# A change to a kernel

A Trainium2 kernel in raw Bass. Each change is traced through the code before it is run; then its result is given, and at the end why.

## The inputs

From the reference program:

~~~python
kernel_name = 'mk_gnn_resnorm_d4_gnn_r32_54eb95'
~~~

The reference program's inputs, by name, type and shape:

~~~text
x: float32 [3125, 128]
src: int32 [100000]
dst: int32 [100000]
edge_type_8: int32 [100000]
edge_weight: float32 [100000]
L1_gnn_W: float32 [128, 128]
L1_gnn_att: float32 [4, 64]
L2_gnn_W_neigh: float32 [128, 128]
L2_gnn_W_self: float32 [128, 128]
L2_gnn_b_self: float32 [128]
L3_gnn_W_rel: float32 [8, 128, 128]
L3_gnn_W_self_w: float32 [128, 128]
L3_gnn_W_self_b: float32 [128]
~~~

## The kernel

This version passes the check below. Parts that the changes do not touch are left out, as marked.

~~~python
from contextlib import ExitStack
import concourse.bass as bass
from concourse import mybir
F32, BF16 = mybir.dt.float32, mybir.dt.bfloat16
I32, U32, U16, I16 = mybir.dt.int32, mybir.dt.uint32, mybir.dt.uint16, mybir.dt.int16
ALU, ACT, AX = mybir.AluOpType, mybir.ActivationFunctionType, mybir.AxisListType
ds = bass.ds
P = 128
NODES, D, EDGES, HEADS, CH, TOPK, TYPES = 3125, 128, 100000, 4, 32, 8, 8
TILES = -(-NODES // P)
NP = TILES * P
FULL, REST = NODES // P, NODES % P
CHUNKS = 3
GE = CHUNKS * P
# ... lines 15 to 19 left out
KEYS = TILES * WIN
OFF = 20000.0
EPS = 1e-5
PARTS = 3
class Steps:
    def __init__(self, eng, sem):
        self.eng, self.sem, self.base, self.n = eng, sem, 0, 0
    def __call__(self, ins, tick=None):
        ins.then_inc(self.sem, 1)
        self.n += 1
        self.eng.wait_ge(self.sem, self.base + self.n)
        if tick is not None:
            self.eng.sem_inc(tick, 1)
    def enter(self, i, per):
        self.start, self.per = self.base + self.n, per
        self.base, self.n = self.start + i * per, 0
    def leave(self, count):
        assert self.n == self.per, (self.n, self.per)
        self.base, self.n = self.start + count * self.per, 0
class Graph:
# ... lines 40 to 44 left out
        self.identb = sb("identb", [P, P], BF16)
# ... lines 46 to 48 left out
    def phase(self):
        ctx = ExitStack()
        self.sems = []
        ctx.callback(self.clear, self.sems)
        return ctx
    def clear(self, sems):
        for sem in sems:
# ... lines 56 to 58 left out
    def sem(self, ctx, name):
        self.names += 1
        self.sems.append(ctx.enter_context(self.nc.semaphore(f"{name}_{self.names}")))
        return self.sems[-1]
    def sbuf(self, ctx, name, shape, dt):
        self.names += 1
        return ctx.enter_context(self.nc.sbuf_tensor(f"{name}_{self.names}", shape, dt))
    def psum(self, ctx, name, shape, dt):
        self.names += 1
        return ctx.enter_context(self.nc.psum_tensor(f"{name}_{self.names}", shape, dt))
def load_edges(eng, dram, tile, sem):
    whole, full = EDGES // GE, EDGES // GE // P
    for t in range(full):
        eng.dma_start(tile[:, t, :], dram[t * P * GE:(t + 1) * P * GE].rearrange("(g e) -> g e", e=GE)).then_inc(sem, 16)
    eng.dma_start(tile[0:whole - full * P, full, :],
                  dram[full * P * GE:whole * GE].rearrange("(g e) -> g e", e=GE)).then_inc(sem, 16)
    eng.dma_start(tile[whole - full * P:whole - full * P + 1, full, 0:EDGES - whole * GE],
                  dram[whole * GE:EDGES].rearrange("(g e) -> g e", g=1)).then_inc(sem, 16)
def constants(g):
    nc = g.nc
    with g.phase() as ctx:
        zeroed, made = g.sem(ctx, "zeroed"), g.sem(ctx, "made")
        block = ctx.enter_context(nc.Block())
        @block.gpsimd
        def _(pool):
            pool.memset(g.ident[:, :], 0.0).then_inc(zeroed, 1)
            pool.memset(g.identb[:, :], 0.0).then_inc(zeroed, 1)
            pool.wait_ge(zeroed, 2)
            for m in (g.ident, g.identb):
                pool.affine_select(out=m[:, :], in_=m[:, :], compare_op=ALU.not_equal, fill=1.0, base=0,
                                   pattern=[[-1, P]], channel_multiplier=1).then_inc(made, 1)
            pool.wait_ge(made, 2)
def window_bases(g):
    nc = g.nc
    with g.phase() as ctx:
# ... lines 94 to 98 left out
        ones = g.sbuf(ctx, "ones", [P, 1], F32)
        total = g.psum(ctx, "total", [1, 1], F32)
        filled, loaded, counted = g.sem(ctx, "filled"), g.sem(ctx, "loaded"), g.sem(ctx, "counted")
        vec = g.sem(ctx, "vec")
        block = ctx.enter_context(nc.Block())
        @block.sync
        def _(sp):
            sp.wait_ge(filled, 1)
            load_edges(sp, g.dst, dst_i, loaded)
# ... lines 108 to 127 left out
        def _(pe):
            pe.wait_ge(vec, 10)
            nc.tensor.matmul(total[:, :], over[:, :], ones[:, :], start=True, stop=True).then_inc(counted, 1)
# ... lines 131 to 136 left out
def group_keys(g, sel):
    nc = g.nc
    with g.phase() as ctx:
        raw, val = {}, {}
# ... lines 141 to 154 left out
        turned, copied = g.sem(ctx, "turned"), g.sem(ctx, "copied")
# ... lines 156 to 160 left out
        block = ctx.enter_context(nc.Block())
        @block.gpsimd
        def _(pool):
            pool.iota(g.keys_row[:, :], [[1, 512]], base=0, channel_multiplier=0).then_inc(counted, 1)
            pool.wait_ge(counted, 1)
        @block.sync
        def _(sp):
            sp.wait_ge(filled, len(raw))
            for name in raw:
                load_edges(sp, dram[name], raw[name], loaded)
        @block.vector
        def _(dve):
# ... lines 173 to 201 left out
            for n, (kind, t) in enumerate(jobs):
                dve.wait_ge(turned, n + 1)
                rows = min(GROUPS - P * t, P)
                nc.vector.tensor_copy(
                    sel[kind][:, P * t:P * t + rows, :],
                    ps[n % 2][:, :].rearrange("p (c g) -> p g c", g=P)[:, 0:rows, :]).then_inc(copied, 1)
            dve.wait_ge(copied, len(jobs))
        @block.tensor
        def _(pe):
            for t in range(GT):
                ins = nc.tensor.transpose(base_ps[:, t * P:(t + 1) * P], g.base[:, t:t + 1], g.ident[:, :])
            ins.then_inc(based, 1)
            n_vec = 6 + GT + ("source" in sel) + 2 * ("typed" in sel) + 5 * ("low" in sel)
            pe.wait_ge(vec, n_vec)
            for n, (kind, t) in enumerate(jobs):
                if n >= 2:
                    pe.wait_ge(copied, n - 1)
                for c in range(CHUNKS):
                    ins = nc.tensor.transpose(ps[n % 2][:, c * P:(c + 1) * P],
                                              val[kind][:, t, c * P:(c + 1) * P], g.ident[:, :])
                ins.then_inc(turned, 1)
def add_edges(g, adj, low, key):
    nc = g.nc
    UN = 3
    with g.phase() as ctx:
        hot_key = g.sbuf(ctx, "hot_key", [P, UN, CHUNKS, KEYS], BF16)
        hot_low = g.sbuf(ctx, "hot_low", [P, UN, CHUNKS, P], BF16)
        count = [g.psum(ctx, "count", [P, KEYS], F32) for _ in range(UN)]
        hots_made, counted, put = g.sem(ctx, "hots_made"), g.sem(ctx, "counted"), g.sem(ctx, "put")
        block = ctx.enter_context(nc.Block())
        @block.vector
        def _(dve):
            dve.sem_inc(counted, UN)
            with dve.Fori(0, GROUPS // UN) as i:
                for b in range(UN):
                    dve.wait_ge(counted, i * UN + b + 1)
                    for c in range(CHUNKS):
                        nc.vector.tensor_scalar(hot_key[:, b, c, :], g.keys_row[:, 0:KEYS],
                                                key[:, ds(i * UN + b, 1), c], None, ALU.is_equal)
                        ins = nc.vector.tensor_scalar(hot_low[:, b, c, :], g.keys_row[:, 0:P],
                                                      low[:, ds(i * UN + b, 1), c], None, ALU.is_equal)
                    ins.then_inc(hots_made, 1)
        @block.tensor
        def _(pe):
            pe.sem_inc(put, UN)
            with pe.Fori(0, GROUPS // UN) as i:
                for b in range(UN):
                    base = nc.tensor.value_load(g.base_row[0:1, ds(i * UN + b, 1)], min_val=0, max_val=NP - WIN)
                    pe.wait_ge(hots_made, i * UN + b + 1)
                    pe.wait_ge(put, i * UN + b + 1)
                    for c in range(CHUNKS):
                        nc.tensor.matmul(count[b][:, :], hot_low[:, b, c, :], hot_key[:, b, c, :],
                                         start=(c == 0), stop=False)
                    pe.wait_ge(put, i * UN + b + UN)
                    nc.tensor.matmul(count[b][:, :], g.identb[:, :], adj[:, :, ds(base, WIN)],
                                     start=False, stop=True).then_inc(counted, 1)
        @block.scalar
        def _(act):
            nc.scalar.preload_act_table(ACT.Copy)
            with act.Fori(0, GROUPS // UN) as i:
                for b in range(UN):
                    base = nc.scalar.value_load(g.base_row[0:1, ds(i * UN + b, 1)], min_val=0, max_val=NP - WIN)
                    act.wait_ge(counted, i * UN + b + UN + 1)
                    nc.scalar.copy(adj[:, :, ds(base, WIN)], count[b][:, :].rearrange("p (t w) -> p t w", w=WIN))\
                      .then_inc(put, 1)
def in_windows(g, work):
    nc = g.nc
    flag = nc.values_load(g.wide[0:1, 0:1], min_val=0, max_val=1)
    with nc.If(flag):
        with nc.Fori(0, WINDOWS):
            with g.phase() as ctx:
                moved = g.sem(ctx, "moved")
                block = ctx.enter_context(nc.Block())
                @block.vector
                def _(dve):
                    nc.vector.tensor_copy(g.base[:, :], g.next_base[:, :]).then_inc(moved, 1)
                    dve.wait_ge(moved, 1)
                    nc.vector.tensor_scalar(g.next_base[:, :], g.next_base[:, :], float(WIN), None,
                                            ALU.add).then_inc(moved, 1)
                    dve.wait_ge(moved, 2)
# ... lines 282 to 363 stand in the diff
    step(nc.vector.tensor_copy(parts(1), rest))
    return nc.vector.tensor_tensor(parts(2), rest, parts(1), ALU.subtract)
class Norm:
    def __init__(self, g, ctx):
        self.nc = g.nc
        self.stats = g.sbuf(ctx, "stats", [P, 6], F32)
        self.mv = g.sbuf(ctx, "mean_var", [P, 2], F32)
        self.eps = g.sbuf(ctx, "eps", [P, 1], F32)
        self.dev = g.sbuf(ctx, "deviation", [P, 1], F32)
        self.inv = g.sbuf(ctx, "inverse", [P, 1], F32)
# ... lines 374 to 377 left out
    def vector(self, dve, step, out, value, n):
# ... lines 379 to 381 left out
        dve.wait_ge(self.dev_ready, n)
        step(nc.vector.reciprocal(self.inv[:, :], self.dev[:, :]))
        return nc.vector.tensor_scalar(out, value, self.mv[:, 0:1], self.inv[:, :], ALU.subtract, ALU.mult)
    def scalar(self, act, n):
        act.wait_ge(self.var_ready, n)
        self.nc.scalar.activation(self.dev[:, :], self.mv[:, 1:2], ACT.Sqrt,
                                  bias=self.eps[:, :]).then_inc(self.dev_ready, 1)
# ... lines 389 to 395 stand in the diff
    with g.phase() as ctx:
        h = [g.sbuf(ctx, "hop_parts", [P, TILES, PW], BF16) for _ in range(2)]
        xin = h[1][:, :, :].rearrange("p t d -> p (t d)").bitcast(F32)[:, 0:TILES * D].rearrange(
            "p (t d) -> p t d", d=D)
        s1 = g.sbuf(ctx, "scale", [P, TILES], F32)
# ... lines 401 to 406 stand in the diff
        acc = [g.psum(ctx, "acc", [P, PW], F32) for _ in range(UN)]
        cleared, loaded, vec, root = g.sem(ctx, "cleared"), g.sem(ctx, "loaded"), g.sem(ctx, "vec"), g.sem(ctx, "root")
        parts_ready, summed, drained = g.sem(ctx, "parts_ready"), g.sem(ctx, "summed"), g.sem(ctx, "drained")
# ... lines 410 to 416 stand in the diff
            sp.wait_ge(cleared, 1)
            load_rows(sp, x, xin, loaded)
            sp.wait_ge(xt_clear, 1)
            for t in range(TILES):
                rows = min(NODES - t * P, P)
                if t >= 2:
                    sp.wait_ge(xt_used, t - 1)
                if t == FULL:
                    sp.wait_ge(xt_clear, 2)
                sp.dma_start(xt[0:rows, t % 2, :], x[t * P:t * P + rows, :]).then_inc(xt_ready[t % 2], 16)
# ... lines 427 to 433 stand in the diff
                        for k in range(TILES):
                            ins = nc.tensor.matmul(acc[b][:, :], adj[:, k, ds((i * UN + b) * P, P)],
                                                   h[hop % 2][:, k, :], start=(k == 0), stop=(k == TILES - 1))
                        ins.then_inc(summed, 1)
        @block.scalar
# ... lines 439 to 444 stand in the diff
                    act.wait_ge(res_ready, t)
                    act.dma_start(x1[(t - 1) * P:t * P, :], res[:, (t - 1) % 2, :]).then_inc(stored[(t - 1) % 2], 16)
            act.wait_ge(res_ready, TILES)
            act.dma_start(x1[(TILES - 1) * P:TILES * P, :], res[:, (TILES - 1) % 2, :])\
               .then_inc(stored[(TILES - 1) % 2], 16)
            act.wait_ge(stored[0], 16 * (TILES - TILES // 2))
            act.wait_ge(stored[1], 16 * (TILES // 2))
        @block.vector
        def _(dve):
            step = Steps(dve, vec)
            dve.sem_inc(drained, UN)
            nc.vector.memset(h[1][:, :, :].rearrange("p t d -> p (t d)").bitcast(U32)[:, FULL * D:TILES * D], 0)\
              .then_inc(cleared, 1)
            norm.start(step)
            step(nc.vector.memset(xt[:, :, :], 0.0))
            dve.sem_inc(xt_clear, 1)
            dve.wait_ge(root, 1)
# ... lines 462 to 474 stand in the diff
                ins = nc.vector.tensor_reduce(val[:, :], acc[b][:, :].rearrange("p (j d) -> p d j", j=PARTS),
                                              AX.X, ALU.add)
                ins.then_inc(drained, 1)
                dve.wait_ge(drained, n + UN + 1)
            for hop in range(HOPS - 1):
                with dve.Fori(0, TILES // UN) as i:
                    step.enter(i, 4 * UN)
                    for b in range(UN):
                        t = i * UN + b
                        total(hop, i, b)
# ... lines 485 to 491 stand in the diff
                    dve.wait_ge(xt_ready[t % 2], 16 * (t // 2))
                    step(nc.vector.memset(xt[:, t % 2, :], 0.0))
                    dve.sem_inc(xt_clear, 1)
                total(HOPS - 1, t // UN, t % UN)
                dve.wait_ge(xt_ready[t % 2], 16 * (t // 2 + 1))
                ins = nc.vector.scalar_tensor_tensor(val[:, :], val[:, :], s1[:, t:t + 1], xt[:, t % 2, :],
                                                     ALU.mult, ALU.add)
                ins.then_inc(xt_used, 1)
# ... lines 500 to 502 left out
                norm.vector(dve, step, res[:, t % 2, :], val[:, :], t + 1).then_inc(res_ready, 1)
                dve.wait_ge(res_ready, t + 1)
ROW = CH + 1
class Attention:
    def __init__(self, g, ctx):
        dram = lambda name, shape: g.nc.dram_tensor(name, shape, F32, kind="Internal").ap()
        self.table = [dram(f"head_rows_{h}", [NP, ROW]) for h in range(HEADS)]
        self.scores = dram("neighbour_scores", [HEADS, NP])
        self.own = g.sbuf(ctx, "own_scores", [P, TILES, HEADS], F32)
        self.theirs = g.sbuf(ctx, "their_scores", [P, TILES, HEADS], F32)
def project(g, att, x1, w, a):
    nc = g.nc
    S = 2 * HEADS
    with g.phase() as ctx:
        wt = g.sbuf(ctx, "w", [P, D], F32)
        w_turned = g.sbuf(ctx, "w_turned", [P, D], F32)
        a_diag = g.sbuf(ctx, "a_diag", [P, S], F32)
        wa = g.sbuf(ctx, "wa", [P, S], F32)
        xt = g.sbuf(ctx, "x_tile", [P, 2, D], F32)
        x_turned = g.sbuf(ctx, "x_turned", [P, D], F32)
        rows = g.sbuf(ctx, "rows", [P, TILES, HEADS, ROW], F32)
        s_row = g.sbuf(ctx, "s_row", [S, NP], F32)
        ps_x, ps_h = g.psum(ctx, "ps_x", [P, D], F32), g.psum(ctx, "ps_h", [P, D], F32)
        ps_s, ps_c = g.psum(ctx, "ps_s", [S, P], F32), g.psum(ctx, "ps_c", [P, S], F32)
# ... lines 527 to 532 left out
        block = ctx.enter_context(nc.Block())
        @block.sync
        def _(sp):
# ... lines 536 to 542 left out
            for t in range(TILES):
                if t >= 2:
                    sp.wait_ge(x_ps, t - 1)
                sp.dma_start(xt[:, t % 2, :], x1[t * P:(t + 1) * P, :]).then_inc(loaded[t % 2], 16)
# ... lines 547 to 577 left out
        def _(act):
            for t in range(TILES):
                act.wait_ge(s_ps, t + 1)
                nc.scalar.copy(s_row[:, t * P:(t + 1) * P], ps_s[:, :]).then_inc(s_sb, 1)
                act.wait_ge(h_ps, t + 1)
                nc.scalar.copy(rows[:, t, :, 0:CH], ps_h[:, :].rearrange("p (h c) -> p h c", h=HEADS)).then_inc(h_sb, 1)
# ... lines 584 to 599 left out
def rank(g, att, code):
    nc = g.nc
    HALF = [(0, 13), (13, TILES)]
    with g.phase() as ctx:
# ... lines 604 to 606 left out
        ones = g.sbuf(ctx, "ones", [P, P], BF16)
        banks = [g.psum(ctx, "rank", [P, 512], F32) for _ in range(7)]
        made, loaded = g.sem(ctx, "made"), g.sem(ctx, "loaded")
        compared, summed, coded, diag = g.sem(ctx, "compared"), g.sem(ctx, "summed"), g.sem(ctx, "coded"), g.sem(ctx, "diag")
        read = g.sem(ctx, "read")
        block = ctx.enter_context(nc.Block())
        @block.gpsimd
        def _(pool):
            pool.memset(later[:, :], 1.0).then_inc(made, 1)
            pool.memset(ones[:, :], 1.0).then_inc(made, 1)
            pool.wait_ge(made, 2)
            pool.affine_select(out=later[:, :], in_=later[:, :], compare_op=ALU.is_gt, fill=0.0, base=0,
                               pattern=[[-1, P]], channel_multiplier=1).then_inc(made, 1)
        @block.sync
        def _(sp):
            for h in range(HEADS):
                if h >= 1:
                    sp.wait_ge(read, h)
                sp.dma_start(score[:, :], att.scores[h:h + 1, :].broadcast_to([P, NP])).then_inc(loaded, 16)
# ... lines 626 to 633 left out
        def _(dve):
            dve.wait_ge(made, 3)
            n = nd = 0
            for h in range(HEADS):
                dve.wait_ge(loaded, 16 * (h + 1))
                for lo, hi in HALF:
                    for t in range(TILES):
                        if n >= 2:
                            dve.wait_ge(summed, n - 1)
                        buf, s = below[:, n % 2, :], att.theirs[:, t, h:h + 1]
                        left, right = min(max(t, lo), hi), min(max(t + 1, lo), hi)
                        if left > lo:
                            ins = nc.vector.tensor_scalar(buf[:, 0:(left - lo) * P], score[:, lo * P:left * P],
                                                          s, None, ALU.is_ge)
                        if hi > right:
                            ins = nc.vector.tensor_scalar(buf[:, (right - lo) * P:(hi - lo) * P],
                                                          score[:, right * P:hi * P], s, None, ALU.is_gt)
                        if left < right:
# ... lines 652 to 656 left out
                            ins = nc.vector.scalar_tensor_tensor(out, own, s, out, ALU.is_gt, ALU.max)
                        ins.then_inc(compared, 1)
                        n += 1
                dve.wait_ge(compared, n)
                dve.sem_inc(read, 1)
        @block.tensor
        def _(pe):
            pe.wait_ge(made, 3)
            n = 0
            for h in range(HEADS):
                for k, (lo, hi) in enumerate(HALF):
                    if h >= 1:
                        pe.wait_ge(coded, 2 * (h - 1) + k + 1)
                    for t in range(TILES):
                        pe.wait_ge(compared, n + 1)
                        for bank, a, b in spans(lo, hi):
                            ins = nc.tensor.matmul(banks[bank][:, 0:b - a], ones[:, :],
                                                   below[:, n % 2, a - lo * P:b - lo * P],
                                                   start=(t == 0), stop=(t == TILES - 1))
                        ins.then_inc(summed, 1)
                        n += 1
        @block.scalar
        def _(act):
            for h in range(HEADS):
                for k, (lo, hi) in enumerate(HALF):
                    act.wait_ge(summed, (2 * h + k + 1) * TILES)
                    for bank, a, b in spans(lo, hi):
                        ins = nc.scalar.activation(code[:, h, a:b], banks[bank][:, 0:b - a], ACT.Copy,
                                                   bias=15.0, scale=16.0)
                    ins.then_inc(coded, 1)
            act.wait_ge(coded, 2 * HEADS)
def attend(g, att, adj, code, x1, x2):
    nc = g.nc
    HK = HEADS * TOPK
    BANK = 1024
    with g.phase() as ctx:
# ... lines 693 to 707 left out
        vec, turned, masked, keyed = (g.sem(ctx, n) for n in ("vec", "turned", "masked", "keyed"))
# ... lines 709 to 713 left out
        block = ctx.enter_context(nc.Block())
        def over_tiles(eng, body, step=None, per=0):
# ... lines 716 to 724 left out
        def _(pe):
            def tile(q, b):
                pe.wait_ge(masked, q + 1)
                for k in range(TILES):
                    ins = nc.tensor.transpose(edges[b][:, k * P:(k + 1) * P],
                                              adj[:, k, ds(q * P, P)], g.identb[:, :])
                ins.then_inc(turned, 1)
            over_tiles(pe, tile)
        @block.gpsimd
        def _(pool):
            def tile(q, b):
                pool.wait_ge(used, q + 1)
                for h in range(HEADS):
                    pool.wait_ge(found, q * HEADS + h + 1)
                    pool.sem_inc(pool_tick, 1)
                    for k in range(TOPK):
                        j = h * TOPK + k
                        pool.indirect_dma_start(rows[:, b, j, :], None, att.table[h],
                                                bass.IndirectOffsetOnAxis(ap=where[:, b, j:j + 1], axis=0))\
                            .then_inc(gathered[b], 16)
            over_tiles(pool, tile)
        @block.sync
        def _(sp):
            with sp.Fori(0, TILES) as t:
                sp.wait_ge(x_used, t + 1)
                sp.dma_start(xt[:, :], x1[ds(t * P, P), :]).then_inc(x_ready, 16)
                sp.wait_ge(res_ready, t + 1)
                sp.dma_start(x2[ds(t * P, P), :], res[:, :]).then_inc(stored, 16)
            sp.wait_ge(stored, 16 * TILES + 16)
        @block.scalar
        def _(act):
            with act.Fori(0, TILES) as t:
                act.wait_ge(e_ready, t + 1)
                nc.scalar.activation(ez[:, :], e[:, :], ACT.Exp).then_inc(ez_ready, 1)
                act.wait_ge(neg_ready, t + 1)
                nc.scalar.activation(neg[:, :], neg[:, :], ACT.Exp).then_inc(elu_ready, 1)
                norm.scalar(act, t + 1)
        @block.vector
        def _(dve):
            step = Steps(dve, vec)
            dve.sem_inc(masked, 2)
            dve.sem_inc(used, 2)
            dve.sem_inc(x_used, 1)
            dve.sem_inc(stored, 16)
# ... lines 769 to 772 left out
            def search(q, b):
                dve.wait_ge(turned, q + 1)
# ... lines 775 to 784 left out
            def combine(q, b, uses):
# ... lines 786 to 808 left out
                nc.vector.tensor_reduce(o[:, :].rearrange("p (h c) -> p h c", h=HEADS),
                                        rows[:, b, :, 0:CH].rearrange("p (h k) c -> p h c k", k=TOPK),
                                        AX.X, ALU.add).then_inc(used, 1)
# ... lines 812 to 816 left out
                nc.vector.scalar_tensor_tensor(o[:, :], o[:, :], -1.0, xt[:, :], ALU.add, ALU.add).then_inc(x_used, 1)
# ... lines 818 to 831 left out
def gather_sum(g, cols, key, x, acc, width, weight=None):
    nc = g.nc
    RING, UN = 9, 3
    with g.phase() as ctx:
# ... lines 836 to 839 left out
        staged, hot_made, summed, added = (g.sem(ctx, n) for n in ("staged", "hot_made", "summed", "added"))
        tick = g.sem(ctx, "tick")
        gathered = [g.sem(ctx, "gathered") for _ in range(RING)]
        block = ctx.enter_context(nc.Block())
        @block.scalar
        def _(act):
            nc.scalar.preload_act_table(ACT.Copy)
            with act.Fori(0, GROUPS // RING) as i:
                for b in range(RING):
                    act.wait_ge(summed, i * RING + b + 1)
                    nc.scalar.copy(spot[:, b, :], cols["source"][:, ds(i * RING + b, 1), :]).then_inc(staged, 1)
        @block.gpsimd
        def _(pool):
            with pool.Fori(0, GROUPS // RING) as i:
                for b in range(RING):
                    pool.wait_ge(staged, i * RING + b + 1)
                    pool.sem_inc(tick, 1)
                    for c in range(CHUNKS):
                        pool.indirect_dma_start(rows[:, b, c, :], None, x,
                                                bass.IndirectOffsetOnAxis(ap=spot[:, b, c:c + 1], axis=0))\
                            .then_inc(gathered[b], 16)
        @block.vector
        def _(dve):
            dve.sem_inc(summed, RING)
            dve.sem_inc(added, UN)
            with dve.Fori(0, GROUPS // UN) as i:
                def make(b):
                    dve.wait_ge(summed, i * UN + b + 1 + RING - UN)
                    for c in range(CHUNKS):
                        at = cols[key][:, ds(i * UN + b, 1), c]
                        if weight:
                            ins = nc.vector.tensor_scalar(hot[:, b, c, :], g.keys_row[:, 0:width], at,
                                                          cols[weight][:, ds(i * UN + b, 1), c],
                                                          ALU.is_equal, ALU.mult)
                        else:
                            ins = nc.vector.tensor_scalar(hot[:, b, c, :], g.keys_row[:, 0:width], at, None,
                                                          ALU.is_equal)
                    ins.then_inc(hot_made, 1)
                def add(b):
                    base = nc.vector.value_load(g.base_row[0:1, ds(i * UN + b, 1)], min_val=0, max_val=NP - WIN)
                    dve.wait_ge(summed, i * UN + b + RING + 1)
                    dve.wait_ge(added, i * UN + b + UN)
                    nc.vector.tensor_tensor(acc[:, :, ds(base, WIN)], acc[:, :, ds(base, WIN)],
                                            sums[b][:, :].rearrange("p (r w) -> p r w", w=WIN),
                                            ALU.add).then_inc(added, 1)
# ... lines 885 to 890 left out
        def _(pe):
            with pe.Fori(0, GROUPS // RING) as i:
                for b in range(RING):
                    pe.wait_ge(hot_made, i * RING + b + 1)
                    pe.wait_ge(added, i * RING + b + 1)
                    pe.wait_ge(gathered[b], i * (16 * CHUNKS) + 16 * CHUNKS)
                    for c in range(CHUNKS):
                        ins = nc.tensor.matmul(sums[b % UN][:, :], rows[:, b, c, :], hot[:, b % UN, c, :],
                                               start=(c == 0), stop=(c == CHUNKS - 1))
                    ins.then_inc(summed, 1)
def combine_layer(g, acc, w_agg, w_self, self_turned, bias, x, out, in_deg):
    nc = g.nc
    R = w_agg.shape[0]
    with g.phase() as ctx:
# ... lines 905 to 908 left out
        ones = g.sbuf(ctx, "ones", [1, P], F32)
        inv = g.sbuf(ctx, "inverse_degree", [P, TILES], F32)
        xt = g.sbuf(ctx, "x_tile", [P, 2, D], F32)
        x_turned = g.sbuf(ctx, "x_turned", [P, 2, D], F32)
        part = g.sbuf(ctx, "part", [P, D], F32)
        val = g.sbuf(ctx, "val", [P, D], F32)
# ... lines 915 to 922 left out
        x_ps, x_sb, summed, part_made, used, res_ready = (
            g.sem(ctx, n) for n in ("x_ps", "x_sb", "summed", "part_made", "used", "res_ready"))
        block = ctx.enter_context(nc.Block())
# ... lines 926 to 944 left out
        def _(pe):
# ... lines 946 to 950 left out
            for t in range(TILES):
# ... lines 952 to 961 left out
                nc.tensor.matmul(ps_s[b][:, :], ones[:, :], brow[:, :], start=True, stop=False)
                pe.wait_ge(x_sb, t + 1)
                nc.tensor.matmul(ps_s[b][:, :], x_turned[:, b, :], ws[:, :], start=False, stop=True)\
                  .then_inc(summed, 1)
        @block.scalar
        def _(act):
            for t in range(TILES):
                act.wait_ge(summed, t + 1)
                if t >= 1:
                    act.wait_ge(used, t)
                if in_deg is None:
                    nc.scalar.copy(part[:, :], ps_a[t % 2][:, :]).then_inc(part_made, 1)
                else:
                    nc.scalar.activation(part[:, :], ps_a[t % 2][:, :], ACT.Copy, scale=inv[:, t:t + 1])\
                      .then_inc(part_made, 1)
                norm.scalar(act, t + 1)
        @block.vector
        def _(dve):
            step = Steps(dve, vec)
# ... lines 981 to 987 stand in the diff
                dve.wait_ge(w_ps, 1)
                nc.vector.tensor_copy(ws[:, :], ps_x[:, :]).then_inc(w_sb, 1)
            else:
                nc.vector.tensor_copy(ws[:, :], ws_in[:, :]).then_inc(w_sb, 1)
            for t in range(TILES):
                b = t % 2
                dve.wait_ge(x_ps, t + 1)
                if t >= 2:
                    dve.wait_ge(summed, t - 1)
                nc.vector.tensor_copy(x_turned[:, b, :], ps_x[:, :]).then_inc(x_sb, 1)
                dve.wait_ge(part_made, t + 1)
                step(nc.vector.tensor_tensor(val[:, :], part[:, :], ps_s[b][:, :], ALU.add))
                if in_deg is None:
                    ins = nc.vector.tensor_tensor(val[:, :], val[:, :], xt[:, b, :], ALU.add)
                else:
                    ins = nc.vector.scalar_tensor_tensor(val[:, :], val[:, :], 0.0, xt[:, b, :], ALU.max, ALU.add)
                ins.then_inc(used, 1)
# ... lines 1005 to 1007 left out
                norm.vector(dve, step, res[:, b, :], val[:, :], t + 1).then_inc(res_ready, 1)
                dve.wait_ge(res_ready, t + 1)
def clear_tiles(g, tiles):
    nc = g.nc
    with g.phase() as ctx:
        zeroed = g.sem(ctx, "zeroed")
        block = ctx.enter_context(nc.Block())
        @block.vector
        def _(dve):
            for t in tiles:
                nc.vector.memset(t, 0).then_inc(zeroed, 1)
            dve.wait_ge(zeroed, len(tiles))
def gather_layer(g, kinds, key, width, weight, x, out, w_agg, w_self, self_turned, bias, in_deg):
    with ExitStack() as ctx:
        acc = g.sbuf(ctx, "acc", [P, width // WIN, NP], F32)
        clear_tiles(g, [acc[:, :, :].bitcast(U32), g.next_base[:, :].bitcast(U32)])
        def work():
            with ExitStack() as inner:
                cols = edge_columns(g, inner, kinds)
                gather_sum(g, cols, key, x, acc, width, weight)
        in_windows(g, work)
        combine_layer(g, acc, w_agg, w_self, self_turned, bias, x, out, in_deg)
def gnn(nc, x, src, dst, edge_type, edge_weight, att_w, att_a, w_neigh, w_self, b_self, w_rel, w_root, b_root, out):
    hidden = [nc.dram_tensor(f"x{n}", [NP, D], F32, kind="Internal").ap() for n in (1, 2, 3)]
    with ExitStack() as ctx:
        g = Graph(nc, ctx, src, dst, edge_type, edge_weight)
        out_deg, in_deg = g.sbuf(ctx, "out_deg", [P, TILES], F32), g.sbuf(ctx, "in_deg", [P, TILES], F32)
        constants(g)
        window_bases(g)
        with ExitStack() as mid:
            adj = g.sbuf(mid, "adj", [P, TILES, NP], BF16)
            clear_tiles(g, [adj[:, :, :].bitcast(U32)])
            def work():
                with ExitStack() as inner:
# ... lines 1042 to 1051 stand in the diff
            rank(g, att, code)
            attend(g, att, adj, code, hidden[0], hidden[1])
        gather_layer(g, ("place", "weight", "source"), "place", WIN, "weight", hidden[1], hidden[2],
                     w_neigh.rearrange("(r i) o -> r i o", r=1), w_self, False, b_self, None)
        gather_layer(g, ("typed", "source"), "typed", TYPES * WIN, None, hidden[2], out,
                     w_rel, w_root, True, b_root, in_deg[:, :])
_INS = ['x', 'src', 'dst', 'edge_type_8', 'edge_weight', 'L1_gnn_W', 'L1_gnn_att', 'L2_gnn_W_neigh',
        'L2_gnn_W_self', 'L2_gnn_b_self', 'L3_gnn_W_rel', 'L3_gnn_W_self_w', 'L3_gnn_W_self_b']
def kernel(**inputs):
# ... lines 1061 to 1069 left out
    out = nc.dram_tensor("out", (NODES, D), F32, kind="ExternalOutput").ap()
# ... lines 1071 to 1073 left out
~~~

## The check

Each version is built for the chip and then run in the instruction-level simulator with its race detector on. The run must end, and the outputs must be finite and agree with the reference within bounds. A version can fail by a data race, a semaphore race, a deadlock, NaN or inf, wrong values, a read of memory that it has not written, or a refusal by the build. The simulator fills memory that was never written with NaN and refuses most reads of bytes that still belong to an earlier tile. The race detector takes semaphore waits and drains, with what follows from them, as order. Queue order serves between TensorE's matmuls and transposes, except in the row-tile case below; on another engine it does not order a compute instruction's write after an earlier compute instruction's read, whatever the distance. It also counts as data races, when nothing orders them, two engines on one PSUM bank and 32-partition quadrant, reads included; two matmuls from different row tiles of one tiling mode into one bank and quadrant; and two Pool instructions in which different Q7 cores both read or both write the same 16 partitions, the cores being counted from each operand's start partition. A wait on an engine's compute instruction covers its earlier compute instructions. Most reads of SBUF or PSUM bytes last written under another tensor's name are refused, padding included.

## Change 1, to the kernel above

~~~diff
--- before.py
+++ after.py
@@ -282,82 +282,114 @@
             work()
     with nc.Else():
         work()
-def degrees(g, adj, out):
-    nc = g.nc
-    with g.phase() as ctx:
-        ones = g.sbuf(ctx, "ones", [P, 1], BF16)
-        total = g.psum(ctx, "total", [P, TILES], F32)
-        made, summed, copied = g.sem(ctx, "made"), g.sem(ctx, "summed"), g.sem(ctx, "copied")
-        block = ctx.enter_context(nc.Block())
+def out_degrees(g, adj, deg):
+    nc = g.nc
+    SHARE = 12
+    with g.phase() as ctx:
+        unused = g.sbuf(ctx, "unused", [P, NP], BF16)
+        by_act, by_dve, whole = g.sem(ctx, "by_act"), g.sem(ctx, "by_dve"), g.sem(ctx, "whole")
+        block = ctx.enter_context(nc.Block())
+        @block.scalar
+        def _(act):
+            for k in range(SHARE):
+                if k >= 1:
+                    act.wait_ge(by_act, k)
+                nc.scalar.activation(unused[:, :], adj[:, k, :], ACT.Copy, accum_out=deg[:, k:k + 1])\
+                  .then_inc(by_act, 1)
         @block.vector
         def _(dve):
-            nc.vector.memset(ones[:, :], 1.0).then_inc(made, 1)
-            dve.wait_ge(summed, TILES)
-            nc.vector.tensor_copy(out[:, :], total[:, :]).then_inc(copied, 1)
-            dve.wait_ge(copied, 1)
-        @block.tensor
-        def _(pe):
-            pe.wait_ge(made, 1)
-            with pe.Fori(0, TILES) as m:
-                for k in range(TILES):
-                    ins = nc.tensor.matmul(total[:, ds(m, 1)], adj[:, k, ds(m * P, P)], ones[:, :],
-                                           start=(k == 0), stop=(k == TILES - 1))
-                ins.then_inc(summed, 1)
+            nc.vector.tensor_reduce(deg[:, SHARE:TILES], adj[:, SHARE:TILES, :], AX.X, ALU.add).then_inc(by_dve, 1)
+            dve.wait_ge(by_act, SHARE)
+            dve.wait_ge(by_dve, 1)
+            nc.vector.tensor_scalar(deg[:, :], deg[:, :], 1.0, None, ALU.add).then_inc(whole, 1)
+            dve.wait_ge(whole, 1)
 def turn(g, adj):
     nc = g.nc
-    SLOTS, BANK = 4, 1024
-    flat = adj[:, :, :].rearrange("p k n -> p (k n)")
-    pairs = [(d, TILES - d) for d in range(1, TILES)]
+    SIDE, SLOTS, BANK = 5, 4, 1024
+    SQUARES = TILES // SIDE
+    W = SIDE * P
+    pairs = [(i, j) for i in range(SQUARES) for j in range(i + 1, SQUARES)]
+    BETWEEN = len(pairs) * SIDE
     with g.phase() as ctx:
         upper = g.psum(ctx, "upper", [P, SLOTS * BANK], BF16)
         lower = g.psum(ctx, "lower", [P, SLOTS * BANK], BF16)
         turned, up_put, low_put = g.sem(ctx, "turned"), g.sem(ctx, "up_put"), g.sem(ctx, "low_put")
-        diag_turned, diag_put = g.sem(ctx, "diag_turned"), g.sem(ctx, "diag_put")
-        block = ctx.enter_context(nc.Block())
+        block = ctx.enter_context(nc.Block())
+        def slot(n, width):
+            return ds((n % SLOTS) * BANK, width)
         @block.tensor
         def _(pe):
-            n = 0
-            for d, count in pairs:
-                with pe.Fori(0, count) as i:
-                    slot = ((i + n) % SLOTS) * BANK
-                    pe.wait_ge(up_put, i + n + 1)
-                    pe.wait_ge(low_put, i + n + 1)
-                    nc.tensor.transpose(upper[:, ds(slot, P)], flat[:, ds(i * (NP + P) + d * P, P)],
-                                        g.identb[:, :])
-                    nc.tensor.transpose(lower[:, ds(slot, P)], flat[:, ds(i * (NP + P) + d * NP, P)],
-                                        g.identb[:, :]).then_inc(turned, 1)
-                n += count
-            for t in range(TILES):
-                pe.wait_ge(low_put, n + SLOTS)
-                if t >= 2:
-                    pe.wait_ge(diag_put, t - 1)
-                nc.tensor.transpose(lower[:, t % 2 * BANK:t % 2 * BANK + P], adj[:, t, t * P:(t + 1) * P],
-                                    g.identb[:, :]).then_inc(diag_turned, 1)
+            for q, (a, b) in enumerate(pairs):
+                with pe.Fori(0, SIDE) as i:
+                    n = i + q * SIDE
+                    pe.wait_ge(up_put, n + 1)
+                    pe.wait_ge(low_put, n + 1)
+                    for j in range(SIDE):
+                        nc.tensor.transpose(upper[:, ds((n % SLOTS) * BANK + j * P, P)],
+                                            adj[:, ds(i + a * SIDE, 1), b * W + j * P:b * W + (j + 1) * P],
+                                            g.identb[:, :])
+                        ins = nc.tensor.transpose(lower[:, ds((n % SLOTS) * BANK + j * P, P)],
+                                                  adj[:, b * SIDE + j, ds(i * P + a * W, P)], g.identb[:, :])
+                    ins.then_inc(turned, 1)
+            with pe.Fori(0, SQUARES) as q:
+                for r in range(SIDE - 1):
+                    n = q * SIDE + BETWEEN + r
+                    pe.wait_ge(up_put, n + 1)
+                    pe.wait_ge(low_put, n + 1)
+                    for j in range(r + 1, SIDE):
+                        nc.tensor.transpose(upper[:, ds((n % SLOTS) * BANK + (j - r - 1) * P, P)],
+                                            adj[:, ds(q * SIDE + r, 1), ds(q * W + j * P, P)], g.identb[:, :])
+                        ins = nc.tensor.transpose(lower[:, ds((n % SLOTS) * BANK + (j - r - 1) * P, P)],
+                                                  adj[:, ds(q * SIDE + j, 1), ds(q * W + r * P, P)],
+                                                  g.identb[:, :])
+                    ins.then_inc(turned, 1)
+                n = q * SIDE + BETWEEN + SIDE - 1
+                pe.wait_ge(low_put, n + 1)
+                for j in range(SIDE):
+                    ins = nc.tensor.transpose(lower[:, ds((n % SLOTS) * BANK + j * P, P)],
+                                              adj[:, ds(q * SIDE + j, 1), ds(q * W + j * P, P)], g.identb[:, :])
+                ins.then_inc(turned, 1)
         @block.scalar
         def _(act):
             act.sem_inc(up_put, SLOTS)
-            n = 0
-            for d, count in pairs:
-                with act.Fori(0, count) as i:
-                    act.wait_ge(turned, i + n + 1)
-                    nc.scalar.copy(flat[:, ds(i * (NP + P) + d * NP, P)],
-                                   upper[:, ds(((i + n) % SLOTS) * BANK, P)]).then_inc(up_put, 1)
-                n += count
+            nc.scalar.preload_act_table(ACT.Copy)
+            for q, (a, b) in enumerate(pairs):
+                with act.Fori(0, SIDE) as i:
+                    n = i + q * SIDE
+                    act.wait_ge(turned, n + 1)
+                    nc.scalar.copy(adj[:, b * SIDE:(b + 1) * SIDE, ds(i * P + a * W, P)],
+                                   upper[:, slot(n, W)].rearrange("p (j c) -> p j c", c=P)).then_inc(up_put, 1)
+            with act.Fori(0, SQUARES) as q:
+                for r in range(SIDE - 1):
+                    n = q * SIDE + BETWEEN + r
+                    act.wait_ge(turned, n + 1)
+                    nc.scalar.copy(adj[:, ds(q * SIDE + r + 1, SIDE - 1 - r), ds(q * W + r * P, P)],
+                                   upper[:, slot(n, W - (r + 1) * P)].rearrange("p (j c) -> p j c", c=P))\
+                      .then_inc(up_put, 1)
+                act.sem_inc(up_put, 1)
         @block.vector
         def _(dve):
             dve.sem_inc(low_put, SLOTS)
-            n = 0
-            for d, count in pairs:
-                with dve.Fori(0, count) as i:
-                    dve.wait_ge(turned, i + n + 1)
-                    nc.vector.tensor_copy(flat[:, ds(i * (NP + P) + d * P, P)],
-                                          lower[:, ds(((i + n) % SLOTS) * BANK, P)]).then_inc(low_put, 1)
-                n += count
-            for t in range(TILES):
-                dve.wait_ge(diag_turned, t + 1)
-                nc.vector.tensor_tensor(adj[:, t, t * P:(t + 1) * P], lower[:, t % 2 * BANK:t % 2 * BANK + P], g.identb[:, :],
-                                        ALU.add).then_inc(diag_put, 1)
-            dve.wait_ge(diag_put, TILES)
+            for q, (a, b) in enumerate(pairs):
+                with dve.Fori(0, SIDE) as i:
+                    n = i + q * SIDE
+                    dve.wait_ge(turned, n + 1)
+                    nc.vector.tensor_copy(adj[:, ds(i + a * SIDE, 1), b * W:(b + 1) * W],
+                                          lower[:, slot(n, W)]).then_inc(low_put, 1)
+            with dve.Fori(0, SQUARES) as q:
+                for r in range(SIDE - 1):
+                    n = q * SIDE + BETWEEN + r
+                    dve.wait_ge(turned, n + 1)
+                    nc.vector.tensor_copy(adj[:, ds(q * SIDE + r, 1), ds(q * W + (r + 1) * P, W - (r + 1) * P)],
+                                          lower[:, slot(n, W - (r + 1) * P)]).then_inc(low_put, 1)
+                n = q * SIDE + BETWEEN + SIDE - 1
+                dve.wait_ge(turned, n + 1)
+                for j in range(SIDE):
+                    ins = nc.vector.tensor_tensor(adj[:, ds(q * SIDE + j, 1), ds(q * W + j * P, P)],
+                                                  lower[:, ds((n % SLOTS) * BANK + j * P, P)], g.identb[:, :],
+                                                  ALU.add)
+                ins.then_inc(low_put, 1)
+            dve.wait_ge(low_put, BETWEEN + SQUARES * SIDE + SLOTS)
 def split(step, nc, parts, value, rest):
     step(nc.vector.tensor_copy(parts(0), value))
     step(nc.vector.tensor_tensor(rest, value, parts(0), ALU.subtract))
@@ -389,7 +421,7 @@
 def load_rows(eng, dram, tile, sem):
     eng.dma_start(tile[:, 0:FULL, :], dram[0:FULL * P, :].rearrange("(t p) d -> p t d", p=P)).then_inc(sem, 16)
     eng.dma_start(tile[0:REST, FULL, :], dram[FULL * P:NODES, :]).then_inc(sem, 16)
-def propagate(g, adj, deg, x, x1):
+def propagate(g, adj, deg, in_deg, x, x1):
     nc = g.nc
     UN, HOPS = 5, 3
     PW = PARTS * D
@@ -401,6 +433,7 @@
         s2 = g.sbuf(ctx, "scale_sq", [P, TILES], F32)
         val = g.sbuf(ctx, "val", [P, D], F32)
         rest = g.sbuf(ctx, "rest", [P, D], F32)
+        unused = g.sbuf(ctx, "unused", [P, NP], BF16)
         xt = g.sbuf(ctx, "x_tile", [P, 2, D], F32)
         res = g.sbuf(ctx, "res", [P, 2, D], F32)
         norm = Norm(g, ctx)
@@ -410,7 +443,7 @@
         xt_ready = [g.sem(ctx, "xt_ready") for _ in range(2)]
         stored = [g.sem(ctx, "stored") for _ in range(2)]
         xt_used, res_ready = g.sem(ctx, "xt_used"), g.sem(ctx, "res_ready")
-        xt_clear = g.sem(ctx, "xt_clear")
+        xt_clear, degree = g.sem(ctx, "xt_clear"), g.sem(ctx, "degree")
         block = ctx.enter_context(nc.Block())
         @block.sync
         def _(sp):
@@ -427,7 +460,7 @@
         @block.tensor
         def _(pe):
             for hop in range(HOPS):
-                pe.wait_ge(parts_ready, (hop + 1) * TILES)
+                pe.wait_ge(parts_ready, hop * TILES + 1)
                 with pe.Fori(0, TILES // UN) as i:
                     for b in range(UN):
                         pe.wait_ge(drained, i * UN + b + hop * TILES + 1)
@@ -439,6 +472,11 @@
         def _(act):
             act.wait_ge(vec, 2)
             nc.scalar.activation(s1[:, :], deg[:, :], ACT.Sqrt).then_inc(root, 1)
+            for k in range(TILES):
+                if k >= 1:
+                    act.wait_ge(degree, k)
+                nc.scalar.activation(unused[:, :], adj[:, k, :], ACT.Copy, accum_out=in_deg[:, k:k + 1])\
+                  .then_inc(degree, 1)
             for t in range(TILES):
                 norm.scalar(act, t + 1)
                 if t >= 1:
@@ -462,13 +500,10 @@
             step(nc.vector.reciprocal(s1[:, :], s1[:, :]))
             step(nc.vector.tensor_tensor(s2[:, :], s1[:, :], s1[:, :], ALU.mult))
             dve.wait_ge(loaded, 32)
-            with dve.Fori(0, TILES) as t:
-                step.enter(t, 4)
-                step(nc.vector.tensor_scalar(val[:, :], xin[:, ds(t, 1), :], s1[:, ds(t, 1)], None, ALU.mult))
-                split(step, nc, lambda j: h[0][:, ds(t, 1), j * D:(j + 1) * D], val[:, :], rest[:, :])\
-                    .then_inc(parts_ready, 1)
-                step.leave(TILES)
-                dve.wait_ge(parts_ready, t + 1)
+            part = lambda j: h[0][:, :, j * D:(j + 1) * D]
+            step(nc.vector.tensor_tensor(xin, xin, s1[:, :].unsqueeze(2).broadcast_to([P, TILES, D]), ALU.mult))
+            split(step, nc, part, xin, xin).then_inc(parts_ready, 1)
+            dve.wait_ge(parts_ready, 1)
             def total(hop, i, b):
                 n = i * UN + b + hop * TILES
                 dve.wait_ge(summed, n + 1)
@@ -485,7 +520,7 @@
                         step(nc.vector.tensor_scalar(val[:, :], val[:, :], s2[:, ds(t, 1)], None, ALU.mult))
                         split(step, nc, lambda j: h[1 - hop % 2][:, ds(t, 1), j * D:(j + 1) * D], val[:, :],
                               rest[:, :]).then_inc(parts_ready, 1)
-                        dve.wait_ge(parts_ready, t + (hop + 1) * TILES + 1)
+                        dve.wait_ge(parts_ready, t + hop * TILES + 2)
                     step.leave(TILES // UN)
             for t in range(TILES):
                 if t == FULL:
@@ -981,7 +1016,7 @@
             step(nc.vector.memset(ones[:, :], 1.0))
             norm.start(step)
             if in_deg is not None:
-                step(nc.vector.tensor_scalar(inv[:, :], in_deg, 1.0, None, ALU.max))
+                step(nc.vector.tensor_scalar(inv[:, :], in_deg, -1.0, 1.0, ALU.add, ALU.max))
                 step(nc.vector.reciprocal(inv[:, :], inv[:, :]))
             dve.wait_ge(w_loaded, 48)
             if self_turned:
@@ -1042,10 +1077,9 @@
                     cols = edge_columns(g, inner, ("low", "key"))
                     add_edges(g, adj, cols["low"], cols["key"])
             in_windows(g, work)
-            degrees(g, adj, in_deg)
+            out_degrees(g, adj, out_deg)
             turn(g, adj)
-            degrees(g, adj, out_deg)
-            propagate(g, adj, out_deg, x, hidden[0])
+            propagate(g, adj, out_deg, in_deg, x, hidden[0])
             att = Attention(g, mid)
             project(g, att, hidden[0], att_w, att_a)
             code = g.sbuf(mid, "code", [P, HEADS, NP], U16)
~~~

### Trace

1. Hunks in order.
   - `degrees` becomes `out_degrees`: ACT row sums for k 0..11, a DVE reduce for 12..24, then +1. Adds `unused` [P, 3200] BF16 and semaphores `by_act`, `by_dve`, `whole`.
   - `turn` is rewritten with 5x5 squares; `upper` and `lower` take 4 banks each. Semaphores `turned`, `up_put`, `low_put` remain, and the diagonal pair goes.
   - `propagate` gains `in_deg`, `unused`, `degree`. The first split works on whole tensors, and the `parts_ready` counts shift.
   - `combine_layer` takes -1 from `in_deg` before the max. The calls in `gnn` follow.

2. Do the degrees keep their meaning? TILES = 25 and NP = 3200. The old second call took column sums of the turned matrix plus identity, which are row sums before turning plus 1. The new code takes row sums of `adj[:, k, :]` and adds 1.0, which is the same. The old `in_deg` was column sums before turning. The new one is row sums after turning, one too high, and `tensor_scalar(inv, in_deg, -1.0, 1.0, ALU.add, ALU.max)` removes that one. The values agree.

3. Are the `out_degrees` accesses ordered? ACT trip k waits `by_act` k before rewriting `unused`. DVE writes columns 12..24 and ACT writes 0..11, which are disjoint. DVE waits `by_act` 12 and `by_dve` 1 before the in-place add, then `whole` 1. Output and accumulator are SBUF and `deg` is F32, so there is no low-precision sum.

4. Space in `propagate`, in bytes per partition: adj 160000, h 38400, s1 and s2 200, val and rest 1024, unused 6400, xt and res 2048, norm 44, degrees 200, ident and identb 768. That makes 209084 against about 208 KiB (224 KiB less 16 KiB). The remaining `Graph` tensors are in left-out lines. It is tight, but the printed lines show no overflow.

5. Does `turn` move the right blocks? For a=0, b=1, i=0: upper j holds the transpose of block (0, 5+j). ACT writes `adj[:, 5:10, 0:128]`, blocks (5+j, 0). Lower j holds the transpose of (5+j, 0), and DVE writes `adj[:, 0, 640:1280]`. Both are right. In square q, r=1: upper slot index j-2 for j=2..4 goes to rows 5q+2..5q+4, column 5q+1, with width 640-256=384. Also right. The diagonal adds `identb` into all five blocks. Every off-diagonal block is read in one step only and written after that step's `turned`, so the in-place turn has no cross-step hazard.

6. Do the slots fit banks? BANK 1024 BF16 is 2048 bytes and five transposes take 1280. Slot n%4 is one bank in each tensor. Transposes keep the input dtype BF16 and their 128-wide runs are even and aligned. ACT reads only `upper`, DVE only `lower`.

7. `low_put` by hand: it starts at 4, each DVE step adds 1 on completion, and step n waits n+1. Step 4 needs 5, so copy 0 has left slot 0. Over 75 steps it reaches 79, equal to `BETWEEN + SQUARES * SIDE + SLOTS`. On the diagonal, the last of five DVE instructions carries the increment, which covers the earlier four.

8. `up_put` in the between-part: it starts at 4 and copy n adds 1 on completion. Step n waits n+1, so copies 0..n-4 are done. Through n = 49 every increment comes from a finished copy.

9. `up_put` in the squares. For q=0, ACT copies n=50..53, then `act.sem_inc(up_put, 1)` stands for n=54. Is that increment ordered after copy 53, or even after copy 50? Before it come only `act.wait_ge(turned, 54)` and the copies; no wait on `up_put` precedes it. The Trainium skill says under PSUM that an increment on a sequencer instruction follows only the dispatch of earlier engine instructions, not their completion.

10. Can a PE wait be met too early? PE reaches `turned` 54 after step 53, which needs `up_put` 54, that is copies 0..49. Copies 50..53 may then all sit in ACT's queue. `sem_inc` fires: `up_put` = 4+50+1 = 55. Copy 50 finishes: 56. PE step 54 waits only `low_put` 55, and DVE may be ahead. Step 55 (q=1, r=0) waits `up_put` 56, meant to be copies 0..51. It can now be met by copies 0..50 plus the bare increment. Step 55 writes slot 55%4 = 3, and copy 51 reads slot 51%4 = 3.

11. Does another line close it? `pe.wait_ge(low_put, 56)` is about DVE and says nothing of ACT. `turned` runs from PE to ACT, the wrong way. Fori brings only loop control on ACT's own sequencer. Elsewhere the code puts a wait before a bare increment, as in `dve.wait_ge(compared, n)` before `dve.sem_inc(read, 1)`; here there is none. So `up_put` 56 can be reached by different increments, with a bank conflict behind it. The pattern recurs for q=1..3.

12. `propagate`'s first split: `xin` sits in h[1], at 12800 of 19200 bytes, and parts go to h[0]. Value and rest are both `xin`; the first three statements of `split` are stepped, and the last reads `xin` before `parts_ready` 1. Hop 0 writes h[1] only afterwards. Counts: hop 0 waits 1, DVE adds 25 per hop, so hop 1 waits 26 and hop 2 waits 51. DVE waits t + hop*25 + 2. These agree.

13. The `in_deg` loop on ACT: each trip waits `degree` k before rewriting `unused`; adj is only read. The last accumulate precedes Sqrt activations whose `dev_ready` DVE waits for, so it is covered.

14. Operand shapes: in transposes and copies `adj[:, ds(..., 1), ...]` gives shapes such as [P, 1, 128] beside [P, 128]. The passing `nc.scalar.copy(spot[:, b, :], cols["source"][:, ds(...), :])` already pairs such shapes. For transpose the Trainium skill does not say, and no refusal is shown.

15. Weighing: values, blocks and most counts hold. The bare `act.sem_inc(up_put, 1)` shares a semaphore with completion increments and is not ordered after them, so the wait for 56 is ambiguous. The forecast is a semaphore race on `up_put`, with the data race on `upper` slot 3 as its consequence. A tight SBUF total is the lesser risk.

Verdict before the run: it fails with a semaphore race (chance of passing: 19 in 100).

### Result

The version failed with a semaphore race.

~~~text
SemaphoreRace: PE (I-2519) waits for semaphore $132 up_put_82 >= 56, which can be met by Activation (I-3164) (incremented it to 55), Activation (I-3190) (incremented it to 56) and also by Activation (I-3164) (incremented it to 55), Activation (I-3259) (incremented it to 59): on hardware the wait may pass after either.
~~~

## Trying a fix

Steps 9 to 11 found it. In the message I-3164 and I-3190 raise `up_put` to 55 and 56, which are the copies for n=50 and 51; I-3259, raising it to 59, is the bare `act.sem_inc(up_put, 1)`. A repair can order that increment after copies 50 to 53.

~~~diff
--- before.py
+++ after.py
@@ -367,4 +367,5 @@
                                    upper[:, slot(n, W - (r + 1) * P)].rearrange("p (j c) -> p j c", c=P))\
                       .then_inc(up_put, 1)
+                act.wait_ge(up_put, n + SLOTS + 1)
                 act.sem_inc(up_put, 1)
         @block.vector
~~~

After the `r` loop `n` is `q * SIDE + BETWEEN + 3`, so the new wait asks for 58, 63, 68, 73 and 78, exactly the starting four plus all earlier copies and bare increments. The increment then follows every copy that PE's wait for 56 counts. No deadlock arises, since PE issues those steps without needing the bare increment. The count is sound and adds no memory; a hidden fault in the rewritten `turn` or `propagate` is the remaining risk. Chance of passing: 87 in 100.

The patched version passed the check.

The pass confirms that waiting for the earlier copies removes the reported race, and that the rest of change 1 passes with it; it was not run on a chip. No run tested the other hunks alone. Ordering the bare increment after copies 50 to 53 is one repair, not the only one: an increment that a wait does not count is also safe when it is ordered after that wait, here PE's waits for 56 to 58. The patch cures the fault and keeps the whole change. It gives up ACT's sequencer running past the last copy of a square before that copy completes. The printed code shows no other place to mend.

## Why change 1 failed

The deciding rule is on the Trainium skill's PSUM page: a sequencer instruction waits only for earlier instructions to be dispatched, so its increment may come before theirs. Before the change, ACT's only bare increment of `up_put` was the opening one by `SLOTS`, ahead of all copies, and the diagonal used `diag_turned` and `diag_put`.

A chip can be harmed (not run): PE may write `upper` slot 3 while ACT still reads copy 51 there, a PSUM collision with wrong data.

The trace in hindsight. Steps 9 to 11 decided it, and they hold. The bank conflict on slot 3 that the trace named as a consequence was not reported; the added wait removes its ground. The space sum in step 4 rested on left-out lines, and step 14 left the transposes' operand shapes open. The patched version keeps those lines, so the result settles both doubts for the check.

To carry over. When a change adds a bare `sem_inc` to a semaphore that engine instructions also raise on completion, look at each wait whose count is meant to be met without it. Where the bare increment can stand in for one of the increments that this wait counts, it must be ordered after them, or after the wait itself. Otherwise it can stand in for the completion of an unfinished instruction.
